# Two-layer block: convolution mixer, routed experts, masked attention and ternary MLP

A Trainium2 kernel in raw Bass, and a series of changes to it. Each change is traced through the code, then its result is given.

A Python list, `SCHEDULE`, is built from the `TIMES` chains, and the tensor, scalar, vector and Pool engines each walk it, emitting only their own part of every step. The first layer convolves key-value products head by head (`conv`, `fold`, `gather`) and then runs a routed expert layer in chunks; the second layer runs in five units of one or two batches, each ending in `hidden`, `hid_lo` and `out`. Several large matmul operands are kept as a high and a low `F32R` half, written by the scalar and the vector engine. The eight PSUM banks are planned in `USES`: the tensor engine increments `filled` of a bank, readers increment `drained`, and the next user of the bank waits for that count. Other semaphores, such as `folded`, `gathered`, `hid_hi` and `hid_lo`, order the reuse of SBUF buffers, several of which share addresses.

## The inputs

The reference program's inputs, by name, type and shape:

~~~text
x: float32 [8, 128, 256]
ctx_2048: float32 [8, 128, 256]
mask_BxS2_bk0: bool [8, 128]
g_xattn: float32 [2]
g_ffn: float32 [2]
L0_xattn_ssm_kernel: float32 [16, 256]
L0_xattn_D: float32 [16]
L0_ffn_gate_w: float32 [64, 256]
L0_ffn_mask_up_w: float32 [8, 256, 8]
L0_ffn_gate_proj_w: float32 [8, 176, 256]
L0_ffn_up_proj_w: float32 [8, 176, 256]
L0_ffn_down_proj_w: float32 [8, 256, 176]
L0_ffn_inv_map: int32 [8, 8]
L1_ffn_w_fc: float32 [640, 256]
L1_ffn_w_proj: float32 [256, 640]
~~~

## The kernel

This version passes the check below. Parts that the changes do not touch are left out, as marked.

~~~python
import numpy as np
import concourse.bass as bass
from concourse import mybir
F32, F32R, I32, U8 = mybir.dt.float32, mybir.dt.float32r, mybir.dt.int32, mybir.dt.uint8
ALU, ACT, AXX = mybir.AluOpType, mybir.ActivationFunctionType, mybir.AxisListType.X
P = 128
B, L = 8, 256
HEADS, HD = 16, 8
Q = 4
RQ = 2
RUNITS = B // RQ
NE, NG, GS = 64, 8, 8
NI = 176
GI = NG * NI
TILES = GI // P
CW = 2 * NI
NCH = GI // CW
NJ = 640
JT = NJ // P
TAPS = 5
YW = TAPS * HD
NKV = 3
KV_BY_DVE = [(0, 0)]
NPROD = 4
EXT = HD + TAPS - 1
ROWS = HD + 1
KPAD = 384
EPS = 1e-5
PART_TILES = [range(0, 4), range(4, 8), range(8, 11)]
NPART = len(PART_TILES)
WORDS = {"gate": 0, "up": 1}
TERNARY = ["fc", "proj"]
TOE_LOADS = [range(0, 2), range(2, 4), range(4, 8), range(8, 12), range(12, 16)]
UNITS = [range(0, 2), range(2, 4), range(4, 6), range(6, 7), range(7, 8)]
LATE_UNIT = 3
RING_LOADS = ["gate0", "gate1", "gate2", "up0", "up1", "up2", "down0", "down1"]
RING_LAST = {"gate0": ("turn_w", "gate", 1), "gate1": ("turn_w", "gate", 3), "gate2": ("turn_w", "gate", 5),
             "up0": ("turn_w", "up", 1), "up1": ("turn_w", "up", 3), "up2": ("turn_w", "up", 5),
             "down0": ("turn_down", 5), "down1": ("turn_down", 5)}
WARMS = [12, 0, 7]
KEEPS = [2, 1, 4, 2, 3, 1]
TIMES = {
    "weights": [17, 23, 24, 32, 36, 46, 47, 48, 50, 51, 60, 62, 63, 64, 65, 72, 76, 77, 83, 88, 91, 102, 122, 123,
        125, 126, 138],
    "lows": [69, 70, 78, 80, 85, 87, 97, 99],
    "consts": [33],
    "onehot": [110],
    "mu": [40, 41],
    "mix1": [54, 55, 71, 81, 90, 94],
    "kv0": [13, 21, 27, 34, 37],
    "conv0": [12, 14, 16, 18, 20, 25, 28, 29, 35, 38, 42, 43, 53, 57, 59, 67],
    "gather0": [22, 31, 45, 49, 61, 66, 73, 79],
    "att0": [84, 86],
    "kv1": [52, 56, 95, 96, 108, 109, 135, 136],
    "conv1": [98, 100, 104, 113, 115, 116, 121, 127, 129, 132, 141, 142, 146, 147, 155, 156],
    "gather1": [124, 131, 134, 145, 152, 153, 158, 161],
    "att1": [165, 166],
    "mask": [190],
    "ternary": [173, 174, 179, 188, 206, 208, 219, 220, 221, 223, 229, 234, 239, 241],
    "chunks": [137, 140, 151, 160, 163, 175, 176, 181, 191, 193, 198, 207, 211, 218, 228, 231, 236, 245, 246, 265,
        267, 271, 273, 288],
    "turns": [149, 154, 164, 170, 178, 182, 186, 192, 194, 203, 210, 216, 227, 232, 237, 243, 248, 252, 262, 268,
        274, 283, 289, 292],
    "downs": [169, 185, 202, 222, 240, 259, 280, 298],
    "keeps": [74, 75, 82, 107, 111, 330],
    "router0": [89, 93, 103, 105, 112, 118, 119, 120, 130],
    "router1": [92, 106, 139, 144, 150, 159, 162, 167, 171],
    "router2": [168, 172, 180, 183, 184, 189, 199, 201, 205],
    "router3": [177, 187, 196, 215, 217, 226, 233, 235, 244],
    "unit0": [195, 197, 200, 204, 209, 212, 213, 214, 230, 249, 250, 257, 261],
    "unit1": [224, 225, 238, 242, 247, 253, 254, 255, 260, 269, 277, 285, 291],
    "unit2": [263, 264, 266, 270, 272, 276, 278, 279, 284, 293, 295, 302, 309],
    "unit3": [281, 282, 290, 296, 299, 303, 307, 308, 311, 314, 317, 318, 322],
    "unit4": [300, 301, 304, 306, 310, 312, 313, 316, 321, 323, 325, 327, 329],
    "low0": [251, 256, 258],
    "low1": [275, 286, 287],
    "low2": [294, 297, 305],
    "low3": [315, 319, 320],
    "low4": [324, 326, 328],
}
def columns_of_part(c):
    return slice(P * PART_TILES[c].start, P * PART_TILES[c].stop)
def cut(c, size):
    cols = columns_of_part(c)
    edges = [cols.start] + [k for k in range(size, GI, size) if cols.start < k < cols.stop] + [cols.stop]
    return [(a // size, slice(a, b), slice(a - cols.start, b - cols.start)) for a, b in zip(edges, edges[1:])]
def make_schedule():
    def conv(half):
        return [[("conv", half, h)] + [("fold", half, h // 2)] * (h % 2) for h in range(HEADS)]
    def one_by_one(steps):
        return [[step] for step in steps]
    def router(r):
        return one_by_one((kind, "moe", r) if kind in ("stat", "norm") else (kind, r) for kind in (
            "stat", "norm", "turn_x", "logits", "top", "turn_top", "flat", "soft", "turn_soft"))
    def layer1(u):
        return one_by_one([("stat", "cross", u), ("norm", "cross", u), ("turn_0", u), ("scores", u), ("turn_p", u),
                           ("read", u), ("stat", "mlp", u), ("norm", "mlp", u), ("turn_1", u), ("hidden", u, 0),
                           ("hidden", u, 1), ("hidden", u, 2), ("out", u)])
# ... lines 99 to 129 left out
    for name, pieces in chains.items():
        timed += [(t, len(timed) + k, piece) for k, (t, piece) in enumerate(zip(TIMES[name], pieces, strict=True))]
        assert TIMES[name] == sorted(TIMES[name])
    start = [("warm", WARMS[0]), ("stat", "mix", 0), ("turn_ctx", 0, 0), ("turn_ctx", 0, 1), ("norm", "mix", 0),
             ("kv", 0, 0), ("warm", WARMS[1]), ("turn_q", 0, 0), ("turn_q", 0, 1), ("kv", 0, 1), ("warm", WARMS[2]), ("kv", 0, 2)]
    return start + [step for _, _, piece in sorted(timed) for step in piece]
def check_order(schedule):
    at = {step: i for i, step in enumerate(schedule)}
    for r in range(RUNITS):
        for b in range(r * RQ, (r + 1) * RQ):
            assert at["flat", r] < at["chunk", b, 0]
    for b in range(B):
        for c in range(NPART):
            assert at["chunk", b, c] < at["turn_a", b, c]
        assert at["turn_a", b, NPART - 1] < at["down", b]
    for u, bs in enumerate(UNITS):
        assert at["down", bs[-1]] < at["stat", "cross", u]
        if u:
            for kind in ("turn_0", "scores", "turn_p", "read", "turn_1", "out"):
                assert at[kind, u - 1] < at[kind, u]
            if u < LATE_UNIT:
                assert at["out", u - 1] < at["hidden", u, 0]
            else:
                assert at["hidden", u - 1, 2] < at["hidden", u, 0] and at["hid_lo", u - 1, 2] < at["hid_lo", u, 0]
                assert at["chunk", B - 1, NPART - 1] < at["turn_1", u]
        for jp in range(3):
            assert at["hidden", u, jp] < at["hid_lo", u, jp] < at["out", u]
            assert jp < 2 or at["hid_lo", u, jp - 2] < at["hidden", u, jp]
    assert at["mu_hi",] < at["mu_lo",] < at["mask_up", "gate", 0]
    assert at["consts",] < at["turn_att", 0, 0] and at["onehot",] < at["turn_top", 0]
    assert at["mask",] < at["scores", 0]
    for w in ("gate", "up"):
        for c in range(NCH):
            assert at["mask_up", w, c] < at["mask_lo", w, c] < at["turn_x", 0]
    assert at["tern_sum", "proj"] < at["out", 0]
    for half in range(2):
        assert at["gather", half, HEADS // 2 - 1] < at["turn_att", half, 0]
        for r in range(half * Q // RQ, (half + 1) * Q // RQ):
            assert at["turn_att", half, r % (Q // RQ)] < at["stat", "moe", r]
        for h in range(HEADS):
            assert at["conv", half, h] < at["gather", half, h // 2]
            if half or h >= 2 * NKV:
                assert at["kv", half, h // 2] < at["conv", half, h]
    assert at["conv", 0, HEADS - 1] < at["conv", 1, 0] and at["conv", 1, HEADS - 1] < at["stat", "moe", 2]
SCHEDULE = make_schedule()
# ... lines 175 to 187 left out
    def free_one(choice, n):
        while choice[n % len(choice)] in held.values():
            n += 1
        return n
    def use(key, bank, reads):
        uses[key] = (bank, n_use[bank], n_read[bank], reads)
        n_use[bank] += 1
        n_read[bank] += reads
# ... lines 196 to 233 left out
USES = plan_psum()
NORMS = [s[1:] for s in SCHEDULE if s[0] == "stat"]
# ... lines 236 to 239 left out
def batches_of(which, k):
    if which == "mix":
        return range(k * Q, (k + 1) * Q)
    return range(k * RQ, (k + 1) * RQ) if which == "moe" else UNITS[k]
def columns_of(r):
    half, i = divmod(r * RQ, Q)
    return half, slice(i * P, (i + RQ) * P)
def rows_normed(which, k):
    return sum(len(batches_of(*m)) for m in NORMS[:NORMS.index((which, k)) + 1] if by_scalar(*m) == by_scalar(which, k))
def by_scalar(which, k):
    return which == "moe" and k > 0
def scalar_norms(n):
    return sum(by_scalar(*m) for m in NORMS[:n])
def scaled_late(which):
    return which in ("cross", "mlp")
HIDDEN = [(u, j) for _, u, j in (s for s in SCHEDULE if s[0] == "hidden")]
def build(nc, x, ctx_rows, mask, g_xattn, g_ffn, kernel_rev, skip, gate_w, mask_up_w, gate_p, up_p, down_p, inv_map,
          w_fc, w_proj, out):
    at = [((nc.sbuf_base + 31) // 32) * 32]
    def region(size):
        start = at[0]
        at[0] += -(-size // 32) * 32
        assert at[0] <= nc.sbuf_usable_end, at[0] - nc.sbuf_usable_end
        return start
    def sb(name, shape, dt=F32, offset=None):
        size = int(np.prod(shape[1:])) * (1 if dt == U8 else 4)
        return nc.alloc_sbuf_tensor_at(name, shape, dt, offset=region(size) if offset is None else offset)
    x_res = sb("x_res", [P, B, L])
    ctx = sb("ctx", [P, B, L])
    ctx_ext = sb("ctx_ext", [P, 2, HEADS, 2, Q, EXT])
    split_at = region(4 * 8 * GI)
    w_split = sb("w_split", [P, 2, 2, 2, GI], F32R, split_at)
    d_split = sb("d_split", [P, TILES, 2, L], F32R)
    m_stack = sb("m_stack", [P, 2, GI], F32R)
    fc_at = region(4 * 2 * NJ)
    fc_t = sb("fc_t", [P, 2, NJ], F32R, fc_at)
    proj_at = region(4 * JT * L)
    proj_t = sb("proj_t", [P, JT, L], F32R, proj_at)
    def router_rows(r, start):
        return (sb(f"rt{r}", [P, 4, RQ * NE], F32, start), sb(f"top_t{r}", [NE, RQ * P], F32, start + 16 * RQ * NE))
# ... lines 280 to 308 left out
    lag_rows = nc.dram_tensor("lag_rows", (HEADS, KPAD), F32).ap()
    att = sb("att", [P, 2 * Q, HEADS, HD])
    mixer_end = at[0]
    at[0] = mixer_at
    xt.append(sb("xt1", [P, 2, 2, 512], F32R))
    soft_t.append(sb("soft_t1", [P, 2, 512], F32R))
    hid_at = region(4 * JT * 4 * P)
    hid_t = sb("hid_t", [P, JT, 2, 2 * P], F32R, hid_at)
    tern_w = sb("tern_w", [P, 2, 2 * NJ], F32, hid_at)
    x1t = sb("x1t", [P, 2, 2, 2 * P], F32R)
    hid_late = [sb(f"hid_late{k}", [P, JT, 2, P], F32R, split_at + 4 * JT * 2 * P * k) for k in range(2)]
    x1t_late = [sb(f"x1t_late{k}", [P, 2, 2, P], F32R, split_at + 4 * JT * 4 * P + 4 * 4 * P * k) for k in range(2)]
    hid_of = [hid_t, hid_t, hid_t] + hid_late
    x1t_of = [x1t, x1t, x1t] + x1t_late
    qt = sb("qt", [P, 2, 2 * P])
    neg = sb("neg", [P, B * P])
    s_att = sb("s_att", [P, 2, P])
    tern_tmp = sb("tern_tmp", [P, NJ])
    pt = sb("pt", [P, 2 * P])
    relu_at = region(4 * 4 * 512)
    relu = sb("relu", [P, 2, 512], F32, relu_at)
    hsq = sb("hsq", [P, 2, 512], F32, relu_at + 4 * 2 * 512)
    router_mem += [router_rows(r, relu_at + (r - 2) * 4 * (4 * RQ * NE + RQ * P)) for r in (2, 3)]
# ... lines 332 to 370 left out
    banks = [nc.alloc_psum_tensor(f"bank{k}", [P, 512], F32) for k in range(8)]
    filled = [nc.alloc_semaphore(f"filled{k}") for k in range(8)]
    drained = [nc.alloc_semaphore(f"drained{k}") for k in range(8)]
# ... lines 374 to 402 left out
    mu_wide = mu[:, :, :].rearrange("p t (a c) -> p (t a) c", c=32).unsqueeze(2).broadcast_to([P, 4, 2, 32])
    def mu_blocks(part, low):
        return mu4[:, part, :, :].rearrange("p b (k two c) -> p b k two c", two=2, c=32)[:, :, :, low, :]
    def psum(key):
        return banks[USES[key][0]]
    def claim(eng, key):
        bank, _, before, _ = USES[key]
        if before:
            eng.wait_ge(drained[bank], before)
    def fill(ins, key):
        ins.then_inc(filled[USES[key][0]], 1)
    def wait_filled(eng, key):
        bank, n, _, _ = USES[key]
        eng.wait_ge(filled[bank], n + 1)
    def wait_drained(eng, key, reads=None):
        bank, _, before, n = USES[key]
        eng.wait_ge(drained[bank], before + (n if reads is None else reads))
    def drain(ins, key):
        ins.then_inc(drained[USES[key][0]], 1)
    def group_no(half, g):
        return half * (HEADS // 2) + g
    def view(t, offset, dims):
        whole = t[:]
        return bass.AP(whole.tensor, whole.offset + offset, [list(whole.ap[0])] + [list(d) for d in dims])
    def updates_of_x(eng, which, k):
        if which == "mix":
            eng.wait_ge(x_loaded[1] if k else x_begun, 16)
        elif which == "moe":
            half, p = divmod(k, Q // RQ)
            wait_drained(eng, ("turn_att", half, p))
        elif which == "cross":
            for b in batches_of(which, k):
                wait_drained(eng, ("down", b))
        else:
            wait_drained(eng, ("read", k))
    def wait_normed(eng, which, k):
        eng.wait_ge(scaled if by_scalar(which, k) else normed, rows_normed(which, k))
    def turned(eng, which, k):
        if which == "mix":
            for t in range(2):
                wait_filled(eng, ("turn_q", k, t))
        else:
            wait_filled(eng, ("turn_0" if which == "cross" else "turn_1", k))
    def extended(step):
        kind, half, t = step
        src = psum(step)[:, :].rearrange("p (q h i) -> p q h i", q=Q, h=HEADS)
        dst = (ctx_ext[:, half, :, t, :, :] if kind == "turn_ctx" else
               q_ext[:, :, t * Q:(t + 1) * Q, :]).rearrange("p h q e -> p q h e")
        return [(dst[:, :, :, d0:d0 + n], src[:, :, :, s0:s0 + n]) for d0, s0, n in ((0, 0, HD), (HD, 0, EXT - HD))]
    def make_kv(eng, half, g):
        n = group_no(half, g)
        if n >= NKV:
            hf, gg = divmod(n - NKV, HEADS // 2)
            for h in (2 * gg, 2 * gg + 1):
                wait_filled(eng, ("conv", hf, h))
        base = (half * HEADS + 2 * g) * 2 * Q * EXT
        return eng.tensor_tensor(kv[:, n % NKV], view(ctx_ext, base, [[EXT, 4 * Q], [0, TAPS], [1, HD]]),
                                 view(ctx_ext, base, [[EXT, 4 * Q], [1, TAPS], [1, HD]]), ALU.mult)
    def mixer_free(eng):
        eng.wait_ge(gathered, HEADS)
        for h in (HEADS - 2, HEADS - 1):
            wait_filled(eng, ("conv", 1, h))
        for p in range(2):
            wait_filled(eng, ("turn_att", 1, p))
    block = nc.Block()
    with block:
        @block.sync
        def _(sp):
            def rows_of(src, half):
                return src[half * Q:(half + 1) * Q].rearrange("b p l -> p b l")
            def ring_load(n):
                name = RING_LOADS[n]
                if n >= 3:
                    wait_filled(sp, RING_LAST[RING_LOADS[n - 3]])
                slot = ring[n % 3]
                if name[:-1] in ("gate", "up"):
                    src = (gate_p if name[0] == "g" else up_p).rearrange("g i h -> (g i) h")
                    r0 = 4 * int(name[-1])
                    n_t = min(4, TILES - r0)
                    src = src[r0 * P:(r0 + n_t) * P, :].rearrange("(r p) h -> p r h", p=P)
                    dst = slot[:, 0:n_t * L].rearrange("p (r h) -> p r h", h=L)
                else:
                    kt = int(name[-1])
                    src = down_p[:, kt * P:(kt + 1) * P, :].rearrange("g h i -> h g i")
                    dst = slot[:, :].rearrange("p (g i) -> p g i", i=NI)
                sp.dma_start(dst, src).then_inc(ring_loaded[n % 3], 16)
            sp.dma_start(x_res[:, 0:2, :], x[0:2].rearrange("b p l -> p b l")).then_inc(x_begun, 16)
            sp.dma_start(x_res[:, 2:Q, :], x[2:Q].rearrange("b p l -> p b l")).then_inc(x_loaded[0], 16)
            sp.dma_start(ctx[:, 0:Q, :], rows_of(ctx_rows, 0)).then_inc(ctx_loaded[0], 16)
            sp.wait_ge(lags_stored, 16)
            for k, hs in enumerate(TOE_LOADS):
                src = bass.AP(lag_rows.tensor, hs.start * KPAD, [[1, P], [KPAD, len(hs)], [1, 256]])
                sp.dma_start(toe[:, hs.start:hs.stop, :], src).then_inc(toe_loaded[k], 16)
                if k in (1, 2):
                    ring_load(k - 1)
            ring_load(2)
            sp.dma_start(gates[:, 0:2], g_xattn.partition_broadcast(P)).then_inc(small_loaded, 16)
            sp.dma_start(gates[:, 2:4], g_ffn.partition_broadcast(P)).then_inc(small_loaded, 16)
            sp.dma_start(inv_i[:, :], inv_map.rearrange("a b -> (a b)").partition_broadcast(NE)).then_inc(small_loaded, 16)
            ring_load(3)
            ring_load(4)
            sp.dma_start(ctx[:, Q:B, :], rows_of(ctx_rows, 1)).then_inc(ctx_loaded[1], 16)
            ring_load(5)
            sp.dma_start(x_res[:, Q:B, :], rows_of(x, 1)).then_inc(x_loaded[1], 16)
            for n in range(6, len(RING_LOADS)):
                ring_load(n)
            sp.dma_start(mask_words[:, :], mask.rearrange("b m -> (b m)").partition_broadcast(P)).then_inc(mask_loaded, 16)
            mixer_free(sp)
            sp.dma_start(tern_w[:, 0].rearrange("p (r h) -> p r h", h=L),
                         w_fc.rearrange("(r p) h -> p r h", p=P)).then_inc(tern_loaded[0], 16)
            sp.dma_start(tern_w[:, 1].rearrange("p (r j) -> p r j", j=NJ),
                         w_proj.rearrange("(r p) j -> p r j", p=P)).then_inc(tern_loaded[1], 16)
            for u, bs in enumerate(UNITS):
                wait_drained(sp, ("out", u))
                sp.dma_start(out[bs.start:bs.stop].rearrange("b p l -> p b l"),
                             x_res[:, bs.start:bs.stop, :]).then_inc(stored, 16)
            sp.wait_ge(stored, 16 * len(UNITS))
        SMALL = 16 * 4
        @block.tensor
        def _(pe):
            def split_product(dst, lhs, rhs, start, stop):
                for i, (a, b) in enumerate(((0, 0), (1, 0), (0, 1))):
                    last = pe.matmul(dst, lhs(a), rhs(b), start=start and i == 0, stop=stop and i == 2)
                return last
            def turn(key, pieces, waits=()):
                claim(pe, key)
                for k, (piece, rows, cols) in enumerate(pieces):
                    last = pe.transpose(psum(key)[0:cols, k * rows:(k + 1) * rows], piece, ident[0:rows, 0:rows])
                fill(last, key)
            pe.wait_ge(consts_made, 2)
            for step in SCHEDULE:
# ... lines 534 to 554 left out
                elif kind in ("turn_0", "turn_1"):
                    u = step[1]
                    wait_normed(pe, "cross" if kind == "turn_0" else "mlp", u)
                    turn(step, [(xn1[:, k, t * P:(t + 1) * P], P, P) for t in range(2) for k in range(len(UNITS[u]))])
                elif kind == "conv":
# ... lines 560 to 568 left out
                    def pairs(t):
                        return kv[:, g % NKV, (2 * (h % 2) + t) * Q:(2 * (h % 2) + t + 1) * Q].rearrange(
                            "p q d j -> p q (d j)")
# ... lines 572 to 632 left out
                elif kind == "turn_att":
                    _, half, p = step
                    pe.wait_ge(gathered, group_no(half, HEADS // 2 - 1) + 1)
                    turn(step, [(att[:, t * Q + q].rearrange("p h j -> p (h j)"), P, P) for q in (2 * p, 2 * p + 1) for t in range(2)])
                elif kind == "logits":
# ... lines 638 to 694 left out
                elif kind == "turn_a":
                    _, b, c = step
                    wait_drained(pe, ("up", b, c))
                    turn(step, [(act[:, r * P:(r + 1) * P], P, P) for r in PART_TILES[c]])
                elif kind == "down":
# ... lines 700 to 741 left out
                elif kind == "hidden":
# ... lines 743 to 747 left out
                    n = P * len(UNITS[u])
                    for part in range(2):
                        wait_drained(pe, ("turn_1", u), part + 1)
                        for i, j in enumerate(range(2 * jp, min(2 * jp + 2, JT))):
                            for kt in range(2):
                                last = pe.matmul(psum(step)[:, i * n:(i + 1) * n],
                                                 fc_t[:, kt, j * P:(j + 1) * P], x1t_of[u][:, part, kt, 0:n],
                                                 start=part + i + kt == 0,
                                                 stop=part + kt == 2 and 2 * jp + i == min(2 * jp + 1, JT - 1))
                    fill(last, step)
                elif kind == "out":
                    u = step[1]
                    if u == 0:
                        for k in range(3):
                            wait_drained(pe, ("turn_proj", k))
                    claim(pe, step)
                    for k in range(len(UNITS[u])):
                        for j in range(JT):
                            if k == 0 and j % 2 == 0:
                                pe.wait_ge(hid_lo, 3 * u + j // 2 + 1)
                            for part in range(2):
                                last = pe.matmul(psum(step)[:, k * L:(k + 1) * L],
                                                 hid_of[u][:, j, part, k * P:(k + 1) * P],
                                                 proj_t[:, j, :], start=j + part == 0, stop=j + part == JT)
                    fill(last, step)
        @block.scalar
        def _(act_e):
            def copy(dst, src):
                return act_e.activation(dst, src, ACT.Copy)
            act_e.dma_start(skip_sb[:, :], skip.unsqueeze(1)).then_inc(lags_loaded, 16)
            act_e.dma_start(lags[:, :], kernel_rev).then_inc(lags_loaded, 16)
# ... lines 779 to 782 left out
            for step in SCHEDULE:
# ... lines 784 to 787 left out
                elif kind == "mu_hi":
                    act_e.wait_ge(mu_loaded, 32)
                    for part in range(2):
                        copy(mu_blocks(part, 0), mu_wide).then_inc(mu4_made, 1)
                elif kind == "norm" and by_scalar(*step[1:]):
                    _, which, k = step
# ... lines 794 to 808 left out
                elif kind in ("turn_ctx", "turn_q"):
# ... lines 810 to 813 left out
                    if kind == "turn_q" and half == 1 and t == 0:
                        for h in (HEADS - 2, HEADS - 1):
                            wait_drained(act_e, ("conv", 0, h))
                    for dst, src in extended(step):
                        drain(copy(dst, src), step)
# ... lines 819 to 880 left out
                elif kind == "turn_0":
# ... lines 882 to 885 left out
                    n = P * len(UNITS[u])
                    drain(copy(qt[:, :, 0:n], psum(step)[:, 0:2 * n].rearrange("p (t n) -> p t n", t=2)), step)
                elif kind == "turn_1":
                    u = step[1]
                    wait_filled(act_e, step)
                    if u:
                        wait_filled(act_e, ("up", B - 1, NPART - 1) if u >= LATE_UNIT else ("hidden", u - 1, 2))
                    n = P * len(UNITS[u])
                    drain(copy(x1t_of[u][:, 0, :, 0:n], psum(step)[:, 0:2 * n].rearrange("p (t n) -> p t n", t=2)), step)
                elif kind == "top":
                    r = step[1]
                    act_e.wait_ge(shifted, r + 1)
                    act_e.activation(rts[r][:, 0, :], rts[r][:, 0, :], ACT.Exp).then_inc(router_exp, 1)
                elif kind == "turn_top":
                    r = step[1]
# ... lines 901 to 911 left out
                elif kind == "chunk":
# ... lines 913 to 918 left out
                    if n >= 2:
                        wait_drained(act_e, ("up", (n - 2) // NPART, (n - 2) % NPART))
                    drain(act_e.activation(silu[:, n % 2, 0:w_cols], psum(("gate", b, c))[:, 0:w_cols], ACT.Silu), ("gate", b, c))
                elif kind == "turn_a":
# ... lines 923 to 942 left out
                elif kind == "hidden":
# ... lines 944 to 950 left out
                        act_e.wait_ge(soft_made, RUNITS)
                    if n >= 2:
                        act_e.wait_ge(hid_sq, n - 1)
                    drain(act_e.activation(relu[:, n % 2, 0:nj * rows], psum(step)[:, 0:nj * rows], ACT.Relu), step)
                    wait_drained(act_e, step)
                    if jp == 0:
                        wait_filled(act_e, ("up", B - 1, NPART - 1) if u >= LATE_UNIT else ("out", u - 1) if u else
                                    ("turn_proj", 2))
                    act_e.activation(hid_of[u][:, j0:j0 + nj, 0, 0:rows], relu[:, n % 2, 0:nj * rows].rearrange(
                        "p (j c) -> p j c", c=rows), ACT.Square).then_inc(hid_hi, 1)
        @block.vector
        def _(dve):
            own = [0]
            def mine(ins):
                own[0] += 1
                ins.then_inc(dve_own, 1)
                dve.wait_ge(dve_own, own[0])
            def residue(dst, key, src, hi, reads=1):
                wait_drained(dve, key, reads)
                drain(dve.tensor_tensor(dst, src, hi.bitcast(F32), ALU.subtract), key)
# ... lines 971 to 976 left out
            pairs = [t[:, :].rearrange("p (n k c) -> p n k c", n=2, c=32) for t in (mix_mat, ident)]
            dve.tensor_tensor(pairs[0], pairs[1][:, :, ::-1, :], pairs[1], ALU.subtract).then_inc(mix_made, 1)
            for step in SCHEDULE:
                kind = step[0]
                if kind == "onehot":
                    dve.wait_ge(small_loaded, SMALL)
                    mine(dve.tensor_scalar(inv_i[:, :], inv_i[:, :], NE - 1, NE - 1, ALU.bitwise_and, ALU.bitwise_and))
                    mine(dve.tensor_copy(inv_f[:, :], inv_i[:, :]))
                    dve.tensor_scalar(onehot[:, :], inv_f[:, :], pidx_f[0:NE, 0:1], None, ALU.is_equal).then_inc(onehot_made, 1)
                elif kind == "mu_lo":
                    dve.wait_ge(mu4_made, 2)
                    dve.tensor_tensor(mu_blocks(0, 1), mu_wide, mu_blocks(0, 0).bitcast(F32), ALU.subtract).then_inc(mu4_made, 1)
                elif kind == "stat":
                    _, which, k = step
# ... lines 991 to 1011 left out
                elif kind == "norm" and not by_scalar(*step[1:]):
# ... lines 1013 to 1028 left out
                    if scaled_late(which):
                        for i, b in enumerate(batches_of(which, k)):
                            dve.tensor_scalar(xn1[:, i, :], x_res[:, b, :], mv[:, n % 2, i, 0:1], None,
                                              ALU.subtract).then_inc(normed, 1)
                        continue
                    for i, b in enumerate(batches_of(which, k)):
# ... lines 1035 to 1044 left out
                elif kind == "conv":
                    _, half, h = step
                    if h == 0:
                        for t in range(2):
                            wait_drained(dve, ("turn_q", half, t))
                    hn = half * HEADS + h
                    if hn >= NPROD:
                        dve.wait_ge(folded, (hn - NPROD) // 2 + 1)
                    else:
                        dve.wait_ge(prod_cleared, 1)
                    wait_filled(dve, step)
                    y = psum(step)
                    qb = h * 2 * Q * EXT
                    o = prod[:, hn % NPROD]
                    drain(dve.tensor_tensor(o[:, :, 0:TAPS, 0:HD], view(y, 0, [[YW, 2 * Q], [HD, TAPS], [1, HD]]),
                                            view(q_ext, qb, [[EXT, 2 * Q], [1, TAPS], [1, HD]]), ALU.mult), step)
                    shifted_rows = view(prod, ((hn % NPROD) * 2 * Q * ROWS + TAPS) * HD + 1,
# ... lines 1062 to 1066 left out
                    for t in range(2):
                        wait_drained(dve, ("turn_ctx", half, t))
                    make_kv(dve, half, g).then_inc(kv_beside, 1)
                elif kind == "gather":
                    _, half, g = step
                    n = group_no(half, g)
                    dve.wait_ge(folded, n + 1)
                    if half == 1 and g == 0:
                        for p in range(2):
                            wait_filled(dve, ("turn_att", 0, p))
                    dve.tensor_reduce(att[:, :, 2 * g:2 * g + 2].rearrange("p n h j -> p h n j"),
                                      fold[:, n % 2].rearrange("p (h n) j s -> p h n j s", h=2), AXX,
                                      ALU.add).then_inc(gathered, 1)
                elif kind == "turn_att":
                    _, half, p = step
                    b0 = half * Q + 2 * p
                    if half == 0 and p == 0:
                        dve.wait_ge(tanh_done, 1)
                    dve.wait_ge(x_loaded[half], 16)
# ... lines 1086 to 1123 left out
                elif kind == "tern_sign":
                    _, name, part = step
                    k = TERNARY.index(name)
                    w = tern_w[:, k, part * NJ:(part + 1) * NJ]
                    dve.wait_ge(tern_low, 2 * k + part + 1)
                    dve.scalar_tensor_tensor(out=w, in0=w, scalar=tern[:, k, 2:3], in1=tern_tmp[:, :], op0=ALU.is_gt,
                                             op1=ALU.subtract).then_inc(tern_made, 1)
                elif kind == "mask":
                    dve.wait_ge(mask_loaded, 16)
# ... lines 1133 to 1136 left out
                elif kind == "turn_x":
                    half, cols = columns_of(step[1])
                    residue(xt[half][:, :, 1, cols], step, psum(step)[:, :].rearrange("p (t n) -> p t n", t=2),
                            xt[half][:, :, 0, cols])
                elif kind == "turn_1":
                    n = P * len(UNITS[step[1]])
                    residue(x1t_of[step[1]][:, 1, :, 0:n], step, psum(step)[:, 0:2 * n].rearrange("p (t n) -> p t n", t=2),
                            x1t_of[step[1]][:, 0, :, 0:n])
                elif kind == "logits":
                    r = step[1]
                    if r == Q // RQ:
                        mixer_free(dve)
                    wait_filled(dve, step)
                    z = psum(step)[:, 0:RQ * 2 * NE].rearrange("p (q a e) -> p q e a", q=RQ, a=2)
# ... lines 1151 to 1155 left out
                    dve.tensor_tensor(r0, r1, nmax[:, 0:RQ].unsqueeze(2).broadcast_to([P, RQ, NE]),
                                      ALU.add).then_inc(shifted, 1)
                elif kind == "top":
                    r = step[1]
# ... lines 1160 to 1169 left out
                    mine(last)
                    dve.tensor_tensor(v[3], v[1], v[2], ALU.subtract).then_inc(chosen, 1)
                elif kind == "flat":
                    r = step[1]
# ... lines 1174 to 1186 left out
                    dve.tensor_tensor(v1, v2, gmax[:, 0, 0:RQ * NG].unsqueeze(2).broadcast_to([P, RQ * NG, GS]),
                                      ALU.subtract).then_inc(soft_shifted, 1)
                elif kind == "soft":
                    r = step[1]
# ... lines 1191 to 1202 left out
                    dve.tensor_tensor(parts[:, :, 2:4, :].bitcast(F32R), src, parts[:, :, 0:2, :],
                                      ALU.subtract).then_inc(soft_made, 1)
                elif kind == "chunk":
                    _, b, c = step
                    n = b * NPART + c
                    wait_drained(dve, ("gate", b, c))
                    wait_filled(dve, ("up", b, c))
                    if n == 0:
                        wait_filled(dve, ("turn_down", 5))
# ... lines 1212 to 1231 left out
                elif kind == "scores":
# ... lines 1233 to 1243 left out
                    wait_drained(dve, step)
                    dve.tensor_reduce(nmax1[:, 0:n], s_att[:, 0:n, :], AXX, ALU.max, negate=True).then_inc(s_shifted, 1)
                elif kind == "read":
                    u = step[1]
# ... lines 1248 to 1254 left out
                elif kind == "hidden":
# ... lines 1256 to 1263 left out
                    if n >= 2:
                        dve.wait_ge(hid_lo, n - 1)
                    dve.tensor_tensor(hsq[:, n % 2, 0:w], relu[:, n % 2, 0:w], relu[:, n % 2, 0:w],
                                      ALU.mult).then_inc(hid_sq, 1)
                elif kind == "hid_lo":
                    _, u, jp = step
                    n = HIDDEN.index((u, jp))
                    rows = P * len(UNITS[u])
                    j0, nj = 2 * jp, min(2, JT - 2 * jp)
                    dve.wait_ge(hid_hi, n + 1)
                    dve.wait_ge(hid_sq, n + 1)
                    dve.tensor_tensor(hid_of[u][:, j0:j0 + nj, 1, 0:rows],
                                      hsq[:, n % 2, 0:nj * rows].rearrange("p (j c) -> p j c", c=rows),
                                      hid_of[u][:, j0:j0 + nj, 0, 0:rows].bitcast(F32), ALU.subtract).then_inc(hid_lo, 1)
                elif kind == "out":
                    u = step[1]
                    wait_filled(dve, step)
                    dve.wait_ge(gain_made, u + 1)
                    for k, b in enumerate(UNITS[u]):
                        drain(dve.scalar_tensor_tensor(out=x_res[:, b, :], in0=psum(step)[:, k * L:(k + 1) * L],
# ... lines 1284 to 1286 left out
        def _(pool):
# ... lines 1288 to 1291 left out
            pool.wait_ge(consts_made, 1)
            pool.affine_select(out=ident[:, :], in_=ones[:, :], compare_op=ALU.is_equal, fill=0.0, base=0,
                               pattern=[[1, P]], channel_multiplier=-1).then_inc(consts_made, 1)
            pool.wait_ge(consts_made, 2)
            pool.nop().then_inc(consts_made, 2)
            pool.memset(mu_blocks(1, 1).bitcast(F32), 0.0).then_inc(mu4_cleared, 1)
            pool.memset(view(prod, TAPS * HD, [[ROWS * HD, NPROD * 2 * Q], [HD + 1, 3]]), 0.0).then_inc(prod_cleared, 1)
            pool.wait_ge(lags_loaded, 32)
            pool.tensor_tensor(lags[:, L - 1:L], lags[:, L - 1:L], skip_sb[:, :], ALU.add).then_inc(lags_made, 1)
            for step in SCHEDULE:
                kind = step[0]
                if kind == "stat":
                    n = NORMS.index(step[1:])
# ... lines 1305 to 1310 left out
                    else:
                        pool.tensor_scalar(ve[:, n % 2, 0:rows], mv[:, n % 2, 0:rows, 1], EPS, None, ALU.add).then_inc(pool_own, 1)
                    pool.wait_ge(pool_own, n + 1)
                    if scaled_late(which):
                        pool.tensor_tensor(late[:, int(which == "mlp"), k, 0:rows], ve[:, n % 2, 0:rows],
                                           (minus1 if which == "mlp" else mhalf)[:, 0:rows], ALU.pow).then_inc(rstd_done, 1)
                    else:
                        users = [m for m in NORMS[n % 2:n:2] if not scaled_late(m[0])]
# ... lines 1319 to 1326 left out
                elif kind == "tern_sign":
# ... lines 1328 to 1330 left out
                    if k or part:
                        pool.wait_ge(tern_made, 2 * k + part)
                    pool.tensor_scalar(tern_tmp[:, :], tern_w[:, k, part * NJ:(part + 1) * NJ], tern[:, k, 3:4], None,
                                       ALU.is_lt).then_inc(tern_low, 1)
# ... lines 1335 to 1357 left out
                        for t in range(2):
                            wait_drained(pool, ("turn_ctx", half, t))
                    make_kv(pool, half, g).then_inc(kv_made, 1)
                elif kind == "fold":
                    _, half, g = step
                    n = group_no(half, g)
                    for h in (2 * g + 1, 2 * g):
                        wait_drained(pool, ("conv", half, h))
                    if n >= 2:
                        pool.wait_ge(gathered, n - 1)
                    first = 2 * n % NPROD
                    p4 = prod[:, first:first + 2].rearrange("p a n s j -> p (a n) s j")
                    f = fold[:, n % 2].rearrange("p n j s -> p n s j")
                    pool.tensor_tensor(f, p4[:, :, 0:4, :], p4[:, :, 4:8, :], ALU.add).then_inc(summed, 1)
                    pool.wait_ge(summed, n + 1)
                    last_row = f[:, :, 3, 0:3]
                    pool.tensor_tensor(last_row, last_row, p4[:, :, HD, 0:3], ALU.add).then_inc(folded, 1)
def kernel(**inputs):
    import concourse.bacc as bacc
    from concourse.bass_utils import run_bass_kernel_spmd as run
    a = {k: np.ascontiguousarray(v) for k, v in inputs.items()}
    rev = np.zeros((HEADS, KPAD), np.float32)
    rev[:, 0:L] = a["L0_xattn_ssm_kernel"][:, ::-1]
    arrays = {
        "x": a["x"], "ctx_rows": a["ctx_2048"], "mask": a["mask_BxS2_bk0"].view(np.int32), "g_xattn": a["g_xattn"],
        "g_ffn": a["g_ffn"], "kernel_rev": rev, "skip": a["L0_xattn_D"], "gate_w": a["L0_ffn_gate_w"],
        "mask_up_w": a["L0_ffn_mask_up_w"], "gate_p": a["L0_ffn_gate_proj_w"], "up_p": a["L0_ffn_up_proj_w"],
        "down_p": a["L0_ffn_down_proj_w"], "inv_map": a["L0_ffn_inv_map"], "w_fc": a["L1_ffn_w_fc"],
        "w_proj": a["L1_ffn_w_proj"],
    }
    nc = bacc.Bacc("TRN2", target_bir_lowering=False, num_devices=1)
    args = {n: nc.dram_tensor(f"in_{n}", v.shape, mybir.dt.from_np(v.dtype), kind="ExternalInput").ap()
            for n, v in arrays.items()}
    out = nc.dram_tensor("out_x", (B, P, L), F32, kind="ExternalOutput").ap()
    build(nc, out=out, **args)
    r = run(nc, [{f"in_{n}": v for n, v in arrays.items()}], core_ids=[0])
    return r.results[0]["out_x"]
~~~

## The check

Each version is built for the chip and then run in the instruction-level simulator with its race detector on. The run must end, and the outputs must be finite and agree with the reference within bounds. A version can fail by a data race (a PSUM bank conflict among them), a semaphore race, a deadlock, NaN or inf, wrong values, a read of memory that it has not written, or a refusal by the build. The simulator fills memory that was never written with NaN and refuses most reads of bytes that still belong to an earlier tile.

## Change 1, to the kernel above

~~~diff
--- before.py
+++ after.py
@@ -37,46 +37,45 @@
 RING_LAST = {"gate0": ("turn_w", "gate", 1), "gate1": ("turn_w", "gate", 3), "gate2": ("turn_w", "gate", 5),
              "up0": ("turn_w", "up", 1), "up1": ("turn_w", "up", 3), "up2": ("turn_w", "up", 5),
              "down0": ("turn_down", 5), "down1": ("turn_down", 5)}
-WARMS = [12, 0, 7]
+WARMS = [12, 0, 0]
 KEEPS = [2, 1, 4, 2, 3, 1]
 TIMES = {
-    "weights": [17, 23, 24, 32, 36, 46, 47, 48, 50, 51, 60, 62, 63, 64, 65, 72, 76, 77, 83, 88, 91, 102, 122, 123,
-        125, 126, 138],
-    "lows": [69, 70, 78, 80, 85, 87, 97, 99],
-    "consts": [33],
-    "onehot": [110],
-    "mu": [40, 41],
-    "mix1": [54, 55, 71, 81, 90, 94],
-    "kv0": [13, 21, 27, 34, 37],
-    "conv0": [12, 14, 16, 18, 20, 25, 28, 29, 35, 38, 42, 43, 53, 57, 59, 67],
-    "gather0": [22, 31, 45, 49, 61, 66, 73, 79],
-    "att0": [84, 86],
-    "kv1": [52, 56, 95, 96, 108, 109, 135, 136],
-    "conv1": [98, 100, 104, 113, 115, 116, 121, 127, 129, 132, 141, 142, 146, 147, 155, 156],
-    "gather1": [124, 131, 134, 145, 152, 153, 158, 161],
-    "att1": [165, 166],
-    "mask": [190],
-    "ternary": [173, 174, 179, 188, 206, 208, 219, 220, 221, 223, 229, 234, 239, 241],
-    "chunks": [137, 140, 151, 160, 163, 175, 176, 181, 191, 193, 198, 207, 211, 218, 228, 231, 236, 245, 246, 265,
-        267, 271, 273, 288],
-    "turns": [149, 154, 164, 170, 178, 182, 186, 192, 194, 203, 210, 216, 227, 232, 237, 243, 248, 252, 262, 268,
-        274, 283, 289, 292],
-    "downs": [169, 185, 202, 222, 240, 259, 280, 298],
-    "keeps": [74, 75, 82, 107, 111, 330],
-    "router0": [89, 93, 103, 105, 112, 118, 119, 120, 130],
-    "router1": [92, 106, 139, 144, 150, 159, 162, 167, 171],
-    "router2": [168, 172, 180, 183, 184, 189, 199, 201, 205],
-    "router3": [177, 187, 196, 215, 217, 226, 233, 235, 244],
-    "unit0": [195, 197, 200, 204, 209, 212, 213, 214, 230, 249, 250, 257, 261],
-    "unit1": [224, 225, 238, 242, 247, 253, 254, 255, 260, 269, 277, 285, 291],
-    "unit2": [263, 264, 266, 270, 272, 276, 278, 279, 284, 293, 295, 302, 309],
-    "unit3": [281, 282, 290, 296, 299, 303, 307, 308, 311, 314, 317, 318, 322],
-    "unit4": [300, 301, 304, 306, 310, 312, 313, 316, 321, 323, 325, 327, 329],
-    "low0": [251, 256, 258],
-    "low1": [275, 286, 287],
-    "low2": [294, 297, 305],
-    "low3": [315, 319, 320],
-    "low4": [324, 326, 328],
+    "weights": [-4492, -4480, -2066, -2061, -1755, -1687, -1214, -1195, -1096, -839, -794, -638, -627, -618, -618,
+        -567, -486, -486, -257, -162, -82, 29, 186, 323, 323, 327, 449],
+    "lows": [-592, -531, -399, -362, -190, -145, -58, -15],
+    "consts": [-942],
+    "onehot": [-23],
+    "mu": [-1909, -1909],
+    "mix1": [-1652, -1258, -340, -51, -5, -5],
+    "kv0": [-4713, -3031, -2795, -1719, -1529],
+    "conv0": [-5088, -4774, -4707, -4685, -4391, -2180, -2099, -1983, -1621, -1609, -1299, -1282, -1138, -1078,
+        -950, -737],
+    "gather0": [-2997, -2342, -1641, -1322, -1109, -1029, -471, -366],
+    "att0": [-318, -20],
+    "kv1": [-602, -122, 76, 140, 216, 236, 441, 511],
+    "conv1": [107, 117, 142, 207, 282, 317, 320, 354, 412, 451, 451, 524, 532, 552, 597, 600],
+    "gather1": [320, 407, 504, 518, 567, 598, 603, 627],
+    "att1": [639, 658],
+    "mask": [798],
+    "ternary": [756, 782, 782, 843, 873, 892, 916, 928, 928, 933, 965, 989, 1050, 1093],
+    "chunks": [429, 450, 589, 612, 627, 696, 741, 761, 793, 802, 828, 910, 910, 924, 965, 977, 991, 1087, 1138, 1172, 1363, 1370, 1486, 1643],
+    "turns": [573, 613, 638, 704, 757, 766, 794, 818, 848, 909, 910, 925, 954, 968, 1037, 1093, 1109, 1138, 1259, 1365, 1383, 1525, 1626, 1745],
+    "downs": [656, 782, 876, 928, 1038, 1143, 1446, 1797],
+    "keeps": [143, 143, 153, 196, 260, 2008],
+    "router0": [-257, -6, 43, 134, 146, 210, 265, 314, 381],
+    "router1": [6, 395, 508, 525, 558, 617, 638, 644, 688],
+    "router2": [655, 661, 696, 749, 761, 782, 814, 851, 889],
+    "router3": [694, 711, 750, 902, 923, 937, 965, 971, 1038],
+    "unit0": [787, 792, 812, 830, 920, 925, 934, 945, 970, 1097, 1122, 1161, 1229],
+    "unit1": [940, 967, 995, 1048, 1069, 1104, 1111, 1139, 1162, 1280, 1280, 1442, 1610],
+    "unit2": [1148, 1150, 1182, 1210, 1346, 1381, 1419, 1445, 1506, 1740, 1903, 1977, 2075],
+    "unit3": [1565, 1606, 1706, 1782, 1807, 1926, 1995, 2000, 2133, 2695, 3479, 3479, 4138],
+    "unit4": [1802, 1901, 1931, 1990, 2123, 2435, 2684, 3396, 3887, 4758, 4822, 5023, 5037],
+    "low0": [1097, 1122, 1161],
+    "low1": [1280, 1280, 1442],
+    "low2": [1740, 1903, 1977],
+    "low3": [2695, 3479, 3479],
+    "low4": [4758, 4822, 5023],
 }
 def columns_of_part(c):
     return slice(P * PART_TILES[c].start, P * PART_TILES[c].stop)
@@ -1140,8 +1139,8 @@
                             xt[half][:, :, 0, cols])
                 elif kind == "turn_1":
                     n = P * len(UNITS[step[1]])
-                    residue(x1t_of[step[1]][:, 1, :, 0:n], step, psum(step)[:, 0:2 * n].rearrange("p (t n) -> p t n", t=2),
-                            x1t_of[step[1]][:, 0, :, 0:n])
+                    residue(x1t_of[u][:, 1, :, 0:n], step, psum(step)[:, 0:2 * n].rearrange("p (t n) -> p t n", t=2),
+                            x1t_of[u][:, 0, :, 0:n])
                 elif kind == "logits":
                     r = step[1]
                     if r == Q // RQ:
~~~

The `TIMES` table is rewritten on a new scale, the third entry of `WARMS` becomes 0, and the vector engine's `turn_1` branch indexes `x1t_of` by `u` instead of `step[1]`. Two things are to be checked: whether the new `TIMES` give an order that satisfies `check_order` and the engines' waits, and whether `u` selects the buffer of the unit being turned whenever that branch runs.

The new lists ascend. `out` of unit 1, at 1610, precedes `hidden` of unit 2 at 1740; the last `hidden` and `hid_lo` of unit 2, at 1977, precede unit 3's first at 2695; the last chunk, at 1643, precedes `turn_1` of unit 3 at 2133. `WARMS[1]` was already 0. Where `hidden` and `hid_lo` share a time, the chain added first to `chains` comes first, and `TIMES` lists the units before the lows. The order stands.

`u` is a local of the vector function, reassigned by branches such as `read`, `hid_lo` and `out`. Units 0 to 2 share `x1t`, so a stale `u` among them selects the same buffer. For unit 3, `read` sets 3 at 1926, but `hid_lo` at 1977 and `out` at 2075 set 2. Only `turn_p` of unit 4, at 2123, lies between that and 2133, and no printed vector branch is for that step. With `u` at 2, `residue` reads and writes `x1t`, while the scalar engine wrote the high half into `x1t_late[0]`.

The residue's drain still satisfies the tensor engine's wait for two drains. At 2695, `hidden` with `part` 1 reads `x1t_late[0][:, 1]`, never written. Its bytes, from `split_at` + 11264, still belong to `w_split`, 45056 bytes long. A chip would multiply by old weights.

Verdict: it reads memory that it has not written, or goes out of bounds.

Result: the version read memory that it had not written, or went out of bounds.

~~~text
RuntimeError: Attempt to read data for sbuf tensor x1t_late0_89 (id: 46) accessed memory that's potentially conflicting with
  - w_split_52 (line 265, 
~~~

## Change 2, to the kernel above

~~~diff
--- before.py
+++ after.py
@@ -45,13 +45,13 @@
     "lows": [69, 70, 78, 80, 85, 87, 97, 99],
     "consts": [33],
     "onehot": [110],
-    "mu": [40, 41],
-    "mix1": [54, 55, 71, 81, 90, 94],
-    "kv0": [13, 21, 27, 34, 37],
-    "conv0": [12, 14, 16, 18, 20, 25, 28, 29, 35, 38, 42, 43, 53, 57, 59, 67],
-    "gather0": [22, 31, 45, 49, 61, 66, 73, 79],
+    "mu": [41, 42],
+    "mix1": [55, 56, 71, 81, 90, 94],
+    "kv0": [13, 21, 27, 34, 38],
+    "conv0": [12, 14, 16, 18, 20, 25, 28, 29, 36, 39, 43, 44, 54, 58, 60, 67],
+    "gather0": [22, 31, 35, 49, 53, 66, 73, 79],
     "att0": [84, 86],
-    "kv1": [52, 56, 95, 96, 108, 109, 135, 136],
+    "kv1": [52, 57, 95, 96, 108, 109, 135, 136],
     "conv1": [98, 100, 104, 113, 115, 116, 121, 127, 129, 132, 141, 142, 146, 147, 155, 156],
     "gather1": [124, 131, 134, 145, 152, 153, 158, 161],
     "att1": [165, 166],
~~~

Several `TIMES` entries of the mixer chains are moved, among them two earlier `gather0` steps and slightly later `mu`, `mix1`, `kv0`, `conv0` and `kv1` steps. Two things are to be checked: whether each moved `gather` still follows the `conv` and `fold` steps that feed it, and whether the waits on `folded`, `gathered` and the `kv` slots remain free of cycles in the new order.

The `conv` helper puts head `h` at entry `h` of `conv0` and attaches `fold` of group `h // 2` to each odd head. Group 2 uses heads 4 and 5, at 20 and 25, and its `gather` is now at 35. Group 4 uses heads 8 and 9, at 36 and 39, and its `gather` is now at 53. Both still follow their `conv` and `fold` steps.

At 35 the vector engine waits for `folded` at 3; the next `conv`, head 8, needs `(8 - 4) // 2 + 1`, also 3. At 53 it waits for 5, the count that head 12 needs at 54. Pool's fold 2 waits for one `gathered` (22), and fold 4 for three (35), all earlier entries. Folds 3 and 5, at 29 and 44, wait for the gathers at 31 and 49, which need `folded` at 2 and 4, counts that folds 1 and 3 already supply. `kv` of group 7, at 38, waits for heads 8 and 9, whose own group 4 was written at 21. Group 9, at 57, waits for heads 12 and 13, fed at 34. No circle closes.

Two `weights` entries now tie with `conv` at 36 and 60. `check_order` relates neither pair, and `use` gives each key only the reads already counted on its bank.

Verdict: it passes the check.

Result: the version passed the check.

## Change 3, on top of change 2

~~~diff
--- before.py
+++ after.py
@@ -22,6 +22,7 @@
 NKV = 3
 KV_BY_DVE = [(0, 0)]
 NPROD = 4
+WHOLE = [2, 4]
 EXT = HD + TAPS - 1
 ROWS = HD + 1
 KPAD = 384
@@ -40,7 +41,7 @@
 WARMS = [12, 0, 7]
 KEEPS = [2, 1, 4, 2, 3, 1]
 TIMES = {
-    "weights": [17, 23, 24, 32, 36, 46, 47, 48, 50, 51, 60, 62, 63, 64, 65, 72, 76, 77, 83, 88, 91, 102, 122, 123,
+    "weights": [17, 23, 24, 32, 37, 46, 47, 48, 50, 51, 61, 62, 63, 64, 65, 72, 76, 77, 83, 88, 91, 102, 122, 123,
         125, 126, 138],
     "lows": [69, 70, 78, 80, 85, 87, 97, 99],
     "consts": [33],
@@ -133,8 +134,14 @@
     start = [("warm", WARMS[0]), ("stat", "mix", 0), ("turn_ctx", 0, 0), ("turn_ctx", 0, 1), ("norm", "mix", 0),
              ("kv", 0, 0), ("warm", WARMS[1]), ("turn_q", 0, 0), ("turn_q", 0, 1), ("kv", 0, 1), ("warm", WARMS[2]), ("kv", 0, 2)]
     return start + [step for _, _, piece in sorted(timed) for step in piece]
+def folds_to(n):
+    return sum(k not in WHOLE for k in range(n + 1))
 def check_order(schedule):
     at = {step: i for i, step in enumerate(schedule)}
+    for n in WHOLE:
+        half, h = divmod(2 * n + NPROD, HEADS)
+        if half < 2:
+            assert at["gather", n // (HEADS // 2), n % (HEADS // 2)] < at["conv", half, h]
     for r in range(RUNITS):
         for b in range(r * RQ, (r + 1) * RQ):
             assert at["flat", r] < at["chunk", b, 0]
@@ -1049,7 +1056,7 @@
                             wait_drained(dve, ("turn_q", half, t))
                     hn = half * HEADS + h
                     if hn >= NPROD:
-                        dve.wait_ge(folded, (hn - NPROD) // 2 + 1)
+                        dve.wait_ge(folded, folds_to((hn - NPROD) // 2))
                     else:
                         dve.wait_ge(prod_cleared, 1)
                     wait_filled(dve, step)
@@ -1070,13 +1077,18 @@
                 elif kind == "gather":
                     _, half, g = step
                     n = group_no(half, g)
-                    dve.wait_ge(folded, n + 1)
+                    if n in WHOLE:
+                        for h in (2 * g, 2 * g + 1):
+                            wait_drained(dve, ("conv", half, h))
+                        terms = prod[:, 2 * n % NPROD:2 * n % NPROD + 2].rearrange("p h n s j -> p h n j s")
+                    else:
+                        dve.wait_ge(folded, folds_to(n))
+                        terms = fold[:, n % 2].rearrange("p (h n) j s -> p h n j s", h=2)
                     if half == 1 and g == 0:
                         for p in range(2):
                             wait_filled(dve, ("turn_att", 0, p))
                     dve.tensor_reduce(att[:, :, 2 * g:2 * g + 2].rearrange("p n h j -> p h n j"),
-                                      fold[:, n % 2].rearrange("p (h n) j s -> p h n j s", h=2), AXX,
-                                      ALU.add).then_inc(gathered, 1)
+                                      terms, AXX, ALU.add).then_inc(gathered, 1)
                 elif kind == "turn_att":
                     _, half, p = step
                     b0 = half * Q + 2 * p
@@ -1295,6 +1307,7 @@
             pool.wait_ge(consts_made, 2)
             pool.nop().then_inc(consts_made, 2)
             pool.memset(mu_blocks(1, 1).bitcast(F32), 0.0).then_inc(mu4_cleared, 1)
+            pool.memset(view(prod, HD * HD + 3, [[ROWS * HD, NPROD * 2 * Q], [1, HD - 3]]), 0.0)
             pool.memset(view(prod, TAPS * HD, [[ROWS * HD, NPROD * 2 * Q], [HD + 1, 3]]), 0.0).then_inc(prod_cleared, 1)
             pool.wait_ge(lags_loaded, 32)
             pool.tensor_tensor(lags[:, L - 1:L], lags[:, L - 1:L], skip_sb[:, :], ALU.add).then_inc(lags_made, 1)
@@ -1361,6 +1374,8 @@
                 elif kind == "fold":
                     _, half, g = step
                     n = group_no(half, g)
+                    if n in WHOLE:
+                        continue
                     for h in (2 * g + 1, 2 * g):
                         wait_drained(pool, ("conv", half, h))
                     if n >= 2:
@@ -1369,7 +1384,7 @@
                     p4 = prod[:, first:first + 2].rearrange("p a n s j -> p (a n) s j")
                     f = fold[:, n % 2].rearrange("p n j s -> p n s j")
                     pool.tensor_tensor(f, p4[:, :, 0:4, :], p4[:, :, 4:8, :], ALU.add).then_inc(summed, 1)
-                    pool.wait_ge(summed, n + 1)
+                    pool.wait_ge(summed, folds_to(n))
                     last_row = f[:, :, 3, 0:3]
                     pool.tensor_tensor(last_row, last_row, p4[:, :, HD, 0:3], ALU.add).then_inc(folded, 1)
 def kernel(**inputs):
~~~

For the groups in `WHOLE`, `gather` reduces `prod` directly and Pool skips `fold`; the `folded` and `summed` thresholds use `folds_to`, a memset is added, and two `weights` times move. Two things are to be checked: whether every element of `prod` that the direct reduction reads is written and ordered before it, and whether `folds_to` with the `check_order` assertion protects each `prod` slot until its last read.

`fold` in the version it starts from reads rows 0 to 7 and `p4[:, :, HD, 0:3]`, elements 0 to 66 of each 72-element block. The direct reduction also takes 67 to 71, which the new memset zeroes ahead of `prod_cleared`. `gather` waits until both heads' `conv` products are drained. What it reads is written and ordered.

Group 2 sits in slots `2 * 2 % 4`, 0 and 1, and its `gather` reads them at 35. Head 8, at 36, writes slot `8 % 4`, 0. It waits for `folds_to((8 - 4) // 2)`, which is 2, since only groups 0 and 1 count; both folds concern earlier groups. Its other wait, on its bank's fill, comes from the tensor engine. The reduction signals `gathered`, and head 8 never waits for a third increment of it.

The `check_order` assertion, 35 before 36, fixes issue order only. The Trainium skill, "VectorE: DVE Perf Modes", says a Vector instruction that is not held starts before the earlier one finishes, and all operands here start in quadrant 0, so nothing holds it. The product overwrites `prod` against an unordered read. Group 4 and head 12 repeat the fault later.

Verdict: it fails with a data race.

Result: the version failed with a data race.

~~~text
RaceCondition: Single-core race (core 0)
WRITE(prod_78) without proper synchronization with prior op READ(prod_78) which is DVE instruction #45, but this WRITE is only synchronized with DVE instructions through #38.
Prior Instruction I-2535 : DVE TensorReduce wait:S[drained7]>=4 out=[dt.float32@att_81_set+32:[[1024, 128], [8, 2], [128, 8], [1, 8]]] in=[dt.float32@prod_78_set:[[2304, 128], [72, 16], [1, 8], [8, 9]]] op=AluOpType.add axis=AxisListType.X  update:S[gathered]++1
Current Instruction I-2538 : DVE TensorTensor wait:S[filled7]>=3 out=[dt.float32@prod_78_set:[[2304, 128], [72, 8], [1, 40]]] in=[dt.float32@bank7_set:[[512, 128], [1, 320]], dt.float32@q_ext_76_set+768:[[1536, 128], [12, 8], [1, 5], [1, 8]]] op=AluOpType.mult  update:S[drained7]++1
  Fi
~~~
